# A change to a kernel

A Trainium2 kernel in raw Bass. Each change is traced through the code before it is run; then its result is given, and at the end why.

## The inputs

From the reference program:

~~~python
kernel_name = 'mk_seq_preln_d1_jaxref_r4_00af31'
~~~

The reference program's inputs, by name, type and shape:

~~~text
L0_attn_x: float32 [4, 2048, 256]
L0_attn_Wq: float32 [256, 256]
L0_attn_bq: float32 [256]
L0_attn_Wk: float32 [256, 256]
L0_attn_bk: float32 [256]
L0_attn_Wv: float32 [256, 256]
L0_attn_bv: float32 [256]
L0_attn_Wo: float32 [256, 256]
L0_attn_bo: float32 [256]
L0_ffn_W_r: float32 [256, 256]
L0_ffn_W_k: float32 [256, 256]
L0_ffn_W_v: float32 [256, 256]
L0_ffn_mu_r: float32 [256]
L0_ffn_mu_k: float32 [256]
~~~

## The kernel

This version passes the check below. Parts that the changes do not touch are left out, as marked.

~~~python
from contextlib import ExitStack
import concourse.bass as bass
from concourse import mybir
F32 = mybir.dt.float32
BF16 = mybir.dt.bfloat16
I32 = mybir.dt.int32
ALU = mybir.AluOpType
ACT = mybir.ActivationFunctionType
AX = mybir.AxisListType
P = 128
B, N, C, H = 4, 2048, 256, 16
D = C // H
KH = C // P
TB = 512
TT = TB // P
BLOCKS = B * N // TB
BPB = N // TB
G = 4
UNITS = B * H // G
QB = N // TB
ITS = UNITS * QB
CH = N // P
KB = N // TB
PARTS = 3
PAIRS = ((0, 0), (1, 0), (2, 0), (0, 1), (1, 1), (0, 2))
SR = len(PAIRS) * D
MR = SR + PARTS
QRING = 4
SCALE = float(D) ** 0.5
EPS = 1e-5
RSQRT_SEED = float(0x5F3759DF)
DMA = 16
class Steps:
    CREDIT = 2
    def __init__(self, sem, names):
        self.sem, self.names = sem, names
    def start(self, eng):
        eng.sem_inc(self.sem, self.CREDIT * len(self.names))
    def done(self, ins):
        ins.then_inc(self.sem, 1)
    def done_alone(self, eng):
        eng.sem_inc(self.sem, 1)
    def value(self, block, name):
        return (block + self.CREDIT) * len(self.names) + self.names.index(name) + 1
    def wait(self, eng, block, name):
        eng.wait_ge(self.sem, self.value(block, name))
LN_STEPS = ([f"stats{t}" for t in range(TT)] + ["all stats"] + [f"meanvar{t}" for t in range(TT)] +
            ["eps", "shift", "seed"] + [f"newton{n}{s}" for n in range(3) for s in "abc"] +
            [f"norm{t}" for t in range(TT)])
def settle(eng, sem):
    eng.sem_inc(sem, 1)
# ... lines 52 to 65 left out
    last = "seed"
# ... lines 67 to 70 left out
        steps.done(dve.scalar_tensor_tensor(out=z, in0=t, scalar=-0.5, in1=ve, op0=ALU.mult, op1=ALU.mult))
        steps.wait(dve, blk, f"newton{n}b")
        steps.done(dve.scalar_tensor_tensor(out=y, in0=z, scalar=1.5, in1=y, op0=ALU.add, op1=ALU.mult))
        last = f"newton{n}c"
# ... lines 75 to 83 left out
def stage_project(nc, psum, x, wqT, wkT, wvT, bq, bk, q_d, k_d, v_d):
    with ExitStack() as ctx:
        def sb(name, shape, dt):
            return ctx.enter_context(nc.sbuf_tensor(name, shape, dt))
        def sem(name):
            return ctx.enter_context(nc.semaphore(name))
        ident = sb("p_ident", [P, P], F32)
# ... lines 91 to 114 left out
        PER_SLOT = 4 + 4
        x_v = x.rearrange("b (m t p) c -> (b m) p t c", p=P, t=TT)
        block = ctx.enter_context(nc.Block())
# ... lines 118 to 153 left out
        def _(pool):
            make_identity(pool, ident, s_id)
        @block.vector
        def _(dve):
            ln.start(dve)
            spl.start(dve)
            def norm(blk, s, turn):
                dve.wait_ge(s_x[s], DMA * (turn + 1))
                layernorm(dve, ln, blk, x_sb[s], xn[s], stats, mv, work)
            def pair(turn, last):
                for s in range(2):
                    blk = turn * 2 + s
                    if not (last and s):
                        norm(blk + 1, 1 - s, turn + s)
                    for j, (n, h) in enumerate(jobs):
                        av.wait(dve, blk, f"part0_{n}{h}")
                        spl.done(dve.tensor_tensor(rest[s][:, j, :], full[s][:, j, :],
                                                   parts[s][:, j, 0, :], ALU.subtract))
                        spl.wait(dve, blk, f"rest_{n}{h}")
                        spl.done(dve.tensor_copy(parts[s][:, j, 1, :], rest[s][:, j, :]))
                        spl.wait(dve, blk, f"part1_{n}{h}")
                        spl.done(dve.tensor_tensor(parts[s][:, j, 2, :], rest[s][:, j, :],
                                                   parts[s][:, j, 1, :], ALU.subtract))
            norm(0, 0, 0)
            with dve.Fori(0, BLOCKS // 2 - 1) as turn:
                pair(turn, False)
            pair(BLOCKS // 2 - 1, True)
# ... lines 181 to 186 left out
            def turned(blk, s):
                ln.wait(te, blk, f"norm{TT - 1}")
                for h in range(KH):
                    for t in range(TT):
                        m = te.transpose(psum[:, h, t * P:(t + 1) * P], xn[s][:, t, h * P:(h + 1) * P],
                                         ident[:, :])
                    pt.done(m)
# ... lines 194 to 221 left out
            def keep_turned(blk, s):
                for h in range(KH):
                    pt.wait(ac, blk, f"turned{h}")
                    act.done(ac.copy(xnT[s][:, h, :], psum[:, h, :]))
# ... lines 226 to 245 left out
def stage_attend(nc, psum, q_d, k_d, v_d, num_d, den_d):
    LEAD = CH + 4
    AHEAD = LEAD - CH
    ST, O, SP, TR = 0, 4, 5, 7
    with ExitStack() as ctx:
        def sb(name, shape, dt):
            return ctx.enter_context(nc.sbuf_tensor(name, shape, dt))
        def sem(name):
            return ctx.enter_context(nc.semaphore(name))
        ks = sb("a_ks", [MR, 2, G, N], BF16)
        qs = sb("a_qs", [MR, QRING, G * TB], BF16)
# ... lines 257 to 260 left out
        ident = sb("a_ident", [P, P], BF16)
        mx = sb("a_mx", [P, G * TT, KB], F32)
        m = sb("a_m", [P, G * TT], F32)
        m_rest = sb("a_mrest", [P, G * TT], F32)
        m_parts = sb("a_mparts", [P, PARTS, G * TT], BF16)
        m_rows = sb("a_mrows", [PARTS * G * TT, P], BF16)
# ... lines 267 to 274 left out
        s_sp = sem("a_s_sp")
        s_mx = sem("a_s_mx")
        s_ch = sem("a_s_ch")
        s_mt = sem("a_s_mt")
        s_mc = sem("a_s_mc")
        s_mr = sem("a_s_mr")
        s_pv = sem("a_s_pv")
        s_oe = sem("a_s_oe")
        s_out = sem("a_s_out")
        s_te, s_sp_gate = sem("a_s_te"), sem("a_s_gate")
        K_INC, Q_INC, V_INC = DMA * len(PAIRS), DMA * len(PAIRS), DMA
        M_INC, OUT_INC = DMA * PARTS, DMA * 2 * G
        CHAIN = 5
        block = ctx.enter_context(nc.Block())
        @block.sync
        def _(sp):
            def load_k(piece):
                dst = ks[:, (piece // G) % 2, piece % G, :]
                for r, (_, a) in enumerate(PAIRS):
                    sp.dma_start(dst[r * D:(r + 1) * D, :],
                                 k_d[piece // H, (piece // (H // KH)) % KH, a,
                                     bass.ds((piece % (H // KH)) * D, D), :]).then_inc(s_k, DMA)
# ... lines 297 to 305 left out
                sp.dma_start(v_in[:, (piece // G) % 2, bass.ds(c, CH // G), :],
                             v_d[piece // G, :, bass.ds(c, CH // G), :]).then_inc(s_v, DMA)
            def rows(it):
                sp.wait_ge(s_mc, it + 1)
                settle(sp, s_sp_gate)
                for a in range(PARTS):
                    sp.dma_start(qs[SR + a:SR + a + 1, it % QRING, :].rearrange("o (n p) -> o n p", p=P),
                                 m_rows[a * G * TT:(a + 1) * G * TT, :]).then_inc(s_mr, DMA)
# ... lines 314 to 321 left out
            def body(it, k, q):
                sp.wait_ge(s_st, it * 2 * CH + 1)
                sp.wait_ge(s_vc, it * CH + CH)
                settle(sp, s_sp_gate)
                if k:
                    load_k(it + G)
                    load_v(it + G)
                else:
                    sp.sem_inc(s_k, K_INC)
                    sp.sem_inc(s_v, V_INC)
                if q:
                    load_q(it + QRING - 1)
                else:
                    sp.sem_inc(s_q, Q_INC)
                if not isinstance(it, int) or it + 1 < ITS:
                    rows(it + 1)
                sp.wait_ge(s_k, K_INC * (it + G + 1))
                settle(sp, s_sp_gate)
                sp.wait_ge(s_v, V_INC * (it + G + 1))
                settle(sp, s_sp_gate)
                sp.wait_ge(s_q, Q_INC * (it + QRING))
                settle(sp, s_sp_gate)
                out(it)
            sp.sem_inc(s_out, DMA)
            for n in range(G):
                load_k(n)
                if n < QRING - 1:
                    load_q(n)
# ... lines 350 to 359 left out
        def _(pool):
            make_identity(pool, ident, s_id)
            pool.wait_ge(s_id, 2)
            pool.memset(v_st[:, :, :, :], 0.0).then_inc(s_one, 1)
            pool.wait_ge(s_one, 1)
            pool.memset(v_st[:, :, :, D:D + 1], 1.0).then_inc(s_one, 1)
            for u in range(2):
                pool.wait_ge(s_one, 2 + u)
                pool.memset(ks[SR:MR, u, :, :], 1.0).then_inc(s_one, 1)
            pool.wait_ge(s_one, 4)
            def copy_v(it, c):
                pool.tensor_copy(v_st[:, c, :, 0:D],
                                 v_in[:, (it // QB) % 2, c, :].rearrange("p (g d) -> p g d", g=G)
                                 ).then_inc(s_vc, 1)
            pool.wait_ge(s_v, V_INC * G)
            for c in range(CH):
                copy_v(0, c)
            with pool.Fori(0, ITS - 1) as it:
                for c in range(CH):
                    if c in (0, CH - CH // G):
                        pool.wait_ge(s_v, V_INC * (it + G + (c > 0)))
                    pool.wait_ge(s_pv, it * CH + c + 3)
                    copy_v(it + 1, c)
        @block.scalar
        def _(ac):
            ac.sem_inc(s_exp, 2)
            ac.sem_inc(s_oe, 1)
            with ac.Fori(0, ITS) as it:
                for c in range(CH):
                    ac.wait_ge(s_pv, it * CH + c + 1)
                    for half in range(2):
                        ac.wait_ge(s_st, it * 2 * CH + 2 * c + half + 1)
                        ac.activation(p_sb[:, c % 2, 2 * half:2 * half + 2, :],
                                      psum[:, ST + 2 * half:ST + 2 * half + 2, :], ACT.Exp,
                                      scale=SCALE).then_inc(s_exp, 1)
                ac.wait_ge(s_pv, it * CH + CH + 2)
                ac.wait_ge(s_out, it * OUT_INC + DMA)
                ac.copy(o_sb[:, :], psum[:, O, :]).then_inc(s_oe, 1)
        def stream(it, c):
            late = c >= CH - AHEAD
            return it + 1 + late, (c + AHEAD) % CH, (LEAD + CH * it + c) * KB
        @block.vector
        def _(dve):
            def reduce(pair, tile):
                for kb in range(KB):
                    dve.wait_ge(s_sp, tile + kb + 1)
                    dve.tensor_reduce(mx[:, pair, kb:kb + 1], psum[:, SP + kb % 2, :], AX.X, ALU.max
                                      ).then_inc(s_mx, 1)
            def chain(blk, tiles):
                dve.wait_ge(s_mx, tiles)
                dve.tensor_reduce(m[:, :], mx[:, :, :], AX.X, ALU.max).then_inc(s_ch, 1)
                dve.wait_ge(s_ch, blk * CHAIN + 1)
                dve.wait_ge(s_mt, blk) if not isinstance(blk, int) or blk else None
                dve.tensor_scalar(m_parts[:, 0, :], m[:, :], -1.0, None, ALU.mult).then_inc(s_ch, 1)
                dve.wait_ge(s_ch, blk * CHAIN + 2)
                dve.scalar_tensor_tensor(out=m_rest[:, :], in0=m[:, :], scalar=-1.0, in1=m_parts[:, 0, :],
                                         op0=ALU.mult, op1=ALU.subtract).then_inc(s_ch, 1)
                dve.wait_ge(s_ch, blk * CHAIN + 3)
                dve.tensor_copy(m_parts[:, 1, :], m_rest[:, :]).then_inc(s_ch, 1)
                dve.wait_ge(s_ch, blk * CHAIN + 4)
                dve.tensor_tensor(m_parts[:, 2, :], m_rest[:, :], m_parts[:, 1, :], ALU.subtract
                                  ).then_inc(s_ch, 1)
            def keep_rows(blk):
                dve.wait_ge(s_mt, blk + 1)
                dve.wait_ge(s_mr, M_INC * blk) if not isinstance(blk, int) or blk else None
                dve.tensor_copy(m_rows[:, :], psum[0:PARTS * G * TT, TR, 0:P // 2].bitcast(BF16)
                                ).then_inc(s_mc, 1)
            def body(it, steps):
                for c in steps:
                    blk, pair, tile = stream(it, c)
                    reduce(pair, tile)
                    if pair == CH - 1:
                        chain(blk, tile + KB)
                    if pair == 1 and c:
                        keep_rows(it + 1)
            for pair in range(CH):
                reduce(pair, pair * KB)
            chain(0, CH * KB)
            keep_rows(0)
            for pair in range(AHEAD):
                reduce(pair, (CH + pair) * KB)
            with dve.Fori(0, ITS - 2) as it:
                body(it, range(CH))
            body(ITS - 2, range(CH - AHEAD))
            keep_rows(ITS - 1)
        @block.tensor
        def _(te):
            def scores(it, c, half):
                te.wait_ge(s_exp, it * 2 * CH + 2 * c + half + 1)
                for g in range(2 * half, 2 * half + 2):
                    mm = te.matmul(psum[:, ST + g, :], ks[0:MR, (it // QB) % 2, g, c * P:(c + 1) * P],
                                   qs[0:MR, it % QRING, g * TB:(g + 1) * TB], start=True, stop=True)
                mm.then_inc(s_st, 1)
            def peak(blk, pair, tile, kbs):
                for kb in kbs:
                    te.wait_ge(s_mx, tile + kb - 1) if not isinstance(tile, int) or tile + kb > 1 else None
                    te.matmul(psum[:, SP + kb % 2, :], qs[0:SR, blk % QRING, pair * P:(pair + 1) * P],
                              ks[0:SR, (blk // QB) % 2, pair // TT, kb * TB:(kb + 1) * TB],
                              start=True, stop=True).then_inc(s_sp, 1)
            def turn(blk):
                te.wait_ge(s_ch, CHAIN * (blk + 1))
                te.wait_ge(s_mc, blk) if not isinstance(blk, int) or blk else None
                settle(te, s_te)
                te.transpose(psum[0:PARTS * G * TT, TR, 0:P // 2].bitcast(BF16),
                             m_parts[:, :, :].rearrange("p a n -> p (a n)"), ident[:, :]).then_inc(s_mt, 1)
            def times_v(it, c):
                te.wait_ge(s_exp, it * 2 * CH + 2 * c + 4)
                te.wait_ge(s_vc, it * CH + c + 1)
                if c == 0:
                    te.wait_ge(s_oe, it + 1)
                for g in range(G):
                    mm = te.matmul(psum[32 * g:32 * g + 32, O, :], v_st[:, c, g, :],
                                   p_sb[:, c % 2, g, :], start=(c == 0), stop=(c == CH - 1))
                mm.then_inc(s_pv, 1)
            def body(it, steps):
                te.wait_ge(s_mr, M_INC * (it + 1))
                for c in range(CH):
                    blk, pair, tile = stream(it, c)
                    ahead = c < steps
                    if ahead and c == 0:
                        te.wait_ge(s_k, K_INC * (it + G))
                    if ahead and pair == 3 * TT:
                        te.wait_ge(s_k, K_INC * (it + G + 1))
                    if ahead and pair == 0:
                        te.wait_ge(s_q, Q_INC * (it + 3))
                    scores(it, c, 0)
                    if ahead:
                        peak(blk, pair, tile, (0,))
                    scores(it, c, 1)
                    if ahead:
                        peak(blk, pair, tile, (1,))
                    if c:
                        times_v(it, c - 1)
                    if ahead:
                        peak(blk, pair, tile, (2, 3))
                    if steps and c == CH - AHEAD:
                        turn(it + 1)
                times_v(it, CH - 1)
            te.sem_inc(s_pv, 2)
            te.wait_ge(s_id, 2)
            te.wait_ge(s_q, Q_INC)
            for n in range(G):
                te.wait_ge(s_k, K_INC * (n + 1))
                for pair in range(TT * n, TT * n + TT):
                    peak(0, pair, pair * KB, range(KB))
            te.wait_ge(s_one, 4)
            te.wait_ge(s_q, Q_INC * (QRING - 1))
            turn(0)
            for pair in range(AHEAD):
                peak(1, pair, (CH + pair) * KB, range(KB))
            with te.Fori(0, ITS - 2) as it:
                body(it, CH)
            body(ITS - 2, CH - AHEAD)
            body(ITS - 1, 0)
def stage_invert(nc, den_d, rden_d):
    W = H * B * N // P
    with ExitStack() as ctx:
        d = ctx.enter_context(nc.sbuf_tensor("i_den", [P, W], F32))
        r = ctx.enter_context(nc.sbuf_tensor("i_rden", [P, W], F32))
        s_in, s_r, s_o = (ctx.enter_context(nc.semaphore(f"i_s_{n}")) for n in ("in", "r", "out"))
        block = ctx.enter_context(nc.Block())
        @block.sync
        def _(sp):
            sp.dma_start(d[:, :], den_d.rearrange("h (a w) -> (h a) w", w=W)).then_inc(s_in, DMA)
            sp.wait_ge(s_r, 1)
            sp.dma_start(rden_d.rearrange("h (a w) -> (h a) w", w=W), r[:, :]).then_inc(s_o, DMA)
            sp.wait_ge(s_o, DMA)
        @block.vector
        def _(dve):
            dve.wait_ge(s_in, DMA)
            dve.reciprocal(r[:, :], d[:, :]).then_inc(s_r, 1)
def stage_mix(nc, psum, x, num_d, rden_d, bv, woT, bo, wrT, wkT, wvT, mu_r, mu_k, out):
    with ExitStack() as ctx:
        def sb(name, shape, dt):
            return ctx.enter_context(nc.sbuf_tensor(name, shape, dt))
        def sem(name):
            return ctx.enter_context(nc.semaphore(name))
        def two(name, shape):
            return [sb(f"m_{name}{s}", shape, F32) for s in range(2)]
        ident = sb("m_ident", [P, P], F32)
        w_sb = {n: sb(f"m_w{n}", [P, KH, C], F32) for n in "orkv"}
        col = {n: sb(f"m_{n}", [P, KH], F32) for n in ("bv", "mr", "mk")}
        bo_sb = sb("m_bo", [P, C], F32)
        x_sb, x1 = two("x", [P, TT, C]), two("x1", [P, TT, C])
        num, rden, hT = two("num", [P, KH, TB]), two("rden", [P, KH, TB]), two("hT", [P, KH, TB])
        xn = sb("m_xn", [P, TT, C], F32)
        xT = two("xT", [P, KH, TB + 1])
        diff = sb("m_diff", [P, KH, TB], F32)
        xr, xk = two("xr", [P, KH, TB]), two("xk", [P, KH, TB])
        kr, ka = sb("m_kr", [P, KH, TB], F32), sb("m_ka", [P, KH, TB], F32)
        gate = two("gate", [P, TT, C])
        y = two("y", [P, TT, C])
        stats = sb("m_stats", [P, TT, 6], F32)
        mv = sb("m_mv", [P, TT, 2], F32)
        work = sb("m_work", [P, 5, TT], F32)
        s_w, s_id, s_gate = sem("m_s_w"), sem("m_s_id"), sem("m_s_gate")
        s_in = [sem(f"m_s_in{s}") for s in range(2)]
        s_out = [sem(f"m_s_out{s}") for s in range(2)]
        HH = H // KH
        N_IN = (HH + 2) * KH
        ln = Steps(sem("m_s_ln"), ["x1"] + LN_STEPS)
        pf = Steps(sem("m_s_pf"), ["proj", "turned0", "turned1"])
        pb_ = Steps(sem("m_s_pb"), ["k", "r", "v"])
        gf = Steps(sem("m_s_gf"), ["h0", "h1", "xb"])
        gb = Steps(sem("m_s_gb"), ["sq", "y"])
        af = Steps(sem("m_s_af"), ["bias0", "bias1", "xT0", "xT1"])
        ab = Steps(sem("m_s_ab"), ["relu", "gate"])
        vb = Steps(sem("m_s_vb"), ["prev", "diff", "xk0", "xk1", "xr0", "xr1"])
        vy = Steps(sem("m_s_vy"), ["gated"])
        NW = 4 + 3 + 1
        x_v = x.rearrange("b (m t p) c -> (b m) p t c", p=P, t=TT)
        out_v = out.rearrange("b (m t p) c -> (b m) p t c", p=P, t=TT)
        block = ctx.enter_context(nc.Block())
        def turns(eng, front, back):
            def one(first, last):
                for n in range(BPB):
                    if not (last and n == BPB - 1):
                        front(first + n + 1, n + 1)
                    back(first + n, n)
            front(0, 0)
            with eng.Fori(0, B - 1) as seq:
                one(seq * BPB, False)
            one((B - 1) * BPB, True)
        def uses(blk):
            return blk // 2
        @block.sync
        def _(sp):
            for n, src in (("o", woT), ("r", wrT), ("k", wkT), ("v", wvT)):
                sp.dma_start(w_sb[n][:, :, :], src.rearrange("(k p) n -> p k n", p=P)).then_inc(s_w, DMA)
            for n, src in (("bv", bv), ("mr", mu_r), ("mk", mu_k)):
                sp.dma_start(col[n][:, :], src).then_inc(s_w, DMA)
            sp.dma_start(bo_sb[:, :], bo.rearrange("(o c) -> o c", o=1).to_broadcast([P, C])
                         ).then_inc(s_w, DMA)
            def front(blk, n):
                s = n % 2
                gf.wait(sp, blk - 2, "xb")
                ln.wait(sp, blk - 2, "x1")
                settle(sp, s_gate)
                tok = bass.ds(blk * TB, TB)
                for k in range(KH):
                    sp.dma_start(num[s][:, k, :], num_d[k * P:(k + 1) * P, tok]).then_inc(s_in[s], DMA)
                    for h in range(HH):
                        sp.dma_start(rden[s][h * D:(h + 1) * D, k, :],
                                     rden_d[k * HH + h:k * HH + h + 1, tok].to_broadcast([D, TB])
                                     ).then_inc(s_in[s], DMA)
                    sp.dma_start(x_sb[s][:, 2 * k:2 * k + 2, :], x_v[blk, :, 2 * k:2 * k + 2, :]
                                 ).then_inc(s_in[s], DMA)
            def back(blk, n):
                gb.wait(sp, blk, "y")
                settle(sp, s_gate)
                sp.dma_start(out_v[blk, :, :, :], y[n % 2][:, :, :]).then_inc(s_out[n % 2], DMA)
            for s in range(2):
                sp.sem_inc(s_out[s], DMA)
            def ahead(blk, n):
                if not (isinstance(blk, int) and blk + 2 >= BLOCKS):
                    front(blk + 2, n)
                back(blk, n)
            front(0, 0)
            front(1, 1)
            with sp.Fori(0, B - 1) as seq:
                for n in range(BPB):
                    ahead(seq * BPB + n, n)
            for n in range(BPB):
                ahead((B - 1) * BPB + n, n)
            for s in range(2):
                sp.wait_ge(s_out[s], DMA * (BLOCKS // 2 + 1))
        @block.gpsimd
        def _(pool):
            gf.start(pool)
            gb.start(pool)
            make_identity(pool, ident, s_id)
            pool.wait_ge(s_w, DMA * NW)
            def front(blk, n):
                s = n % 2
                pool.wait_ge(s_in[s], DMA * N_IN * (uses(blk) + 1))
                for k in range(KH):
                    pf.wait(pool, blk - 2, "proj")
                    gf.done(pool.tensor_tensor(hT[s][:, k, :], num[s][:, k, :], rden[s][:, k, :], ALU.mult))
                gf.done(pool.tensor_tensor(x_sb[s][:, :, :], x_sb[s][:, :, :],
                                           bo_sb[:, :].unsqueeze(1).to_broadcast([P, TT, C]), ALU.add))
            def back(blk, n):
                s = n % 2
                ab.wait(pool, blk, "relu")
                pb_.wait(pool, blk - 1, "v")
                gb.done(pool.tensor_tensor(ka[:, :, :], kr[:, :, :], kr[:, :, :], ALU.mult))
                vy.wait(pool, blk, "gated")
                gb.done(pool.tensor_tensor(y[s][:, :, :], y[s][:, :, :], x1[s][:, :, :], ALU.add))
            turns(pool, front, back)
        @block.scalar
        def _(ac):
            af.start(ac)
            ab.start(ac)
            ac.wait_ge(s_w, DMA * NW)
            def front(blk, n):
                s = n % 2
                for k in range(KH):
                    gf.wait(ac, blk, f"h{k}")
                    af.done(ac.activation(hT[s][:, k, :], hT[s][:, k, :], ACT.Identity,
                                          bias=col["bv"][:, k:k + 1]))
                for k in range(KH):
                    pf.wait(ac, blk, f"turned{k}")
                    vb.wait(ac, blk - 1, "prev")
                    af.done(ac.copy(xT[s][:, k, 1:TB + 1], psum[:, 2 + k, :]))
            def back(blk, n):
                s = n % 2
                pb_.wait(ac, blk, "k")
                gb.wait(ac, blk - 1, "sq")
                ab.done(ac.activation(kr[:, :, :], psum[:, 4:6, :], ACT.Relu))
                pb_.wait(ac, blk, "r")
                vy.wait(ac, blk - 2, "gated")
                ab.done(ac.activation(gate[s][:, :, :].rearrange("p t c -> p (t c)"),
                                      psum[:, 6:8, :].rearrange("p a c -> p (a c)"), ACT.Sigmoid))
            turns(ac, front, back)
        @block.vector
        def _(dve):
            for steps in (ln, vb, vy):
                steps.start(dve)
            dve.wait_ge(s_w, DMA * NW)
            def front(blk, n):
                s = n % 2
                pf.wait(dve, blk, "proj")
                gf.wait(dve, blk, "xb")
                gb.wait(dve, blk - 2, "y")
                ln.done(dve.tensor_tensor(x1[s][:, :, :].rearrange("p t c -> p (t c)"),
                                          psum[:, 0:2, :].rearrange("p a c -> p (a c)"),
                                          x_sb[s][:, :, :].rearrange("p t c -> p (t c)"), ALU.add))
                ln.wait(dve, blk, "x1")
                pf.wait(dve, blk - 1, "turned1")
                layernorm(dve, ln, blk, x1[s], xn, stats, mv, work)
                af.wait(dve, blk, "xT1")
                if n % BPB == 0:
                    vb.done(dve.memset(xT[s][:, :, 0:1], 0.0))
                else:
                    vb.done(dve.tensor_copy(xT[s][:, :, 0:1], xT[1 - s][:, :, TB:TB + 1]))
                vb.wait(dve, blk, "prev")
                vb.done(dve.tensor_tensor(diff[:, :, :], xT[s][:, :, 1:TB + 1], xT[s][:, :, 0:TB],
                                          ALU.subtract))
                vb.wait(dve, blk, "diff")
                pb_.wait(dve, blk - 2, "r")
                for name, dst, mu in (("xk", xk, "mk"), ("xr", xr, "mr")):
                    for k in range(KH):
                        vb.done(dve.scalar_tensor_tensor(out=dst[s][:, k, :], in0=diff[:, k, :],
                                                         scalar=col[mu][:, k:k + 1], in1=xT[s][:, k, 0:TB],
                                                         op0=ALU.mult, op1=ALU.add))
            def back(blk, n):
                s = n % 2
                pb_.wait(dve, blk, "v")
                ab.wait(dve, blk, "gate")
                dve.wait_ge(s_out[s], DMA * (uses(blk) + 1))
                vy.done(dve.tensor_tensor(y[s][:, :, :].rearrange("p t c -> p (t c)"),
                                          psum[:, 4:6, :].rearrange("p a c -> p (a c)"),
                                          gate[s][:, :, :].rearrange("p t c -> p (t c)"), ALU.mult))
            turns(dve, front, back)
        @block.tensor
        def _(te):
            pf.start(te)
            pb_.start(te)
            te.wait_ge(s_w, DMA * NW)
            te.wait_ge(s_id, 2)
            def by_token(bank, lhsT, w, steps):
                for t in range(TT):
                    for k in range(KH):
                        mm = te.matmul(psum[:, bank + t // 2, (t % 2) * C:(t % 2 + 1) * C],
                                       lhsT[:, k, t * P:(t + 1) * P], w[:, k, :],
                                       start=(k == 0), stop=(k == KH - 1))
                steps.done(mm)
            def proj(blk, n):
                af.wait(te, blk, "bias1")
                ln.wait(te, blk - 1, "x1")
                by_token(0, hT[n % 2], w_sb["o"], pf)
            def turned(blk, n):
                ln.wait(te, blk, f"norm{TT - 1}")
                af.wait(te, blk - 1, "xT1")
                for h in range(KH):
                    for t in range(TT):
                        mm = te.transpose(psum[:, 2 + h, t * P:(t + 1) * P], xn[:, t, h * P:(h + 1) * P],
                                          ident[:, :])
                    pf.done(mm)
            def products(blk, n):
                s = n % 2
                vb.wait(te, blk, "xk1")
                vy.wait(te, blk - 1, "gated")
                for h in range(KH):
                    for k in range(KH):
                        mm = te.matmul(psum[:, 4 + h, :], w_sb["k"][:, k, h * P:(h + 1) * P], xk[s][:, k, :],
                                       start=(k == 0), stop=(k == KH - 1))
                pb_.done(mm)
                vb.wait(te, blk, "xr1")
                ab.wait(te, blk - 1, "gate")
                by_token(6, xr[s], w_sb["r"], pb_)
            def value(blk, n):
                gb.wait(te, blk, "sq")
                by_token(4, ka, w_sb["v"], pb_)
            pending = []
            def front(blk, n):
                proj(blk, n)
                if isinstance(blk, int) and blk == 0:
                    turned(blk, n)
                else:
                    pending.append((blk, n))
            def back(blk, n):
                products(blk, n)
                if pending:
                    turned(*pending.pop())
                value(blk, n)
            turns(te, front, back)
def build(nc, a):
    dram = nc.dram_tensor
    q_d = dram("q_parts", (BLOCKS, KH, PARTS, P, TB), BF16).ap()
    k_d = dram("k_parts", (B, KH, PARTS, P, N), BF16).ap()
    v_d = dram("v_rows", (UNITS, P, CH, G * D), F32).ap()
    num_d = dram("numerators", (C, B * N), F32).ap()
    den_d = dram("denominators", (H, B * N), F32).ap()
    rden_d = dram("inverse_denominators", (H, B * N), F32).ap()
    with nc.psum_tensor("psum", [P, 8, TB], F32) as psum:
        stage_project(nc, psum, a["x"], a["wqT"], a["wkT"], a["wvT"], a["bq"], a["bk"], q_d, k_d, v_d)
        stage_attend(nc, psum, q_d, k_d, v_d, num_d, den_d)
        stage_invert(nc, den_d, rden_d)
        stage_mix(nc, psum, a["x"], num_d, rden_d, a["bv"], a["woT"], a["bo"], a["fwrT"], a["fwkT"],
                  a["fwvT"], a["mu_r"], a["mu_k"], a["out"])
def kernel(L0_attn_x, L0_attn_Wq, L0_attn_bq, L0_attn_Wk, L0_attn_bk, L0_attn_Wv, L0_attn_bv,
           L0_attn_Wo, L0_attn_bo, L0_ffn_W_r, L0_ffn_W_k, L0_ffn_W_v, L0_ffn_mu_r, L0_ffn_mu_k):
# ... lines 782 to 784 left out
    turned = {"wqT": L0_attn_Wq, "wkT": L0_attn_Wk, "wvT": L0_attn_Wv, "woT": L0_attn_Wo,
              "fwrT": L0_ffn_W_r, "fwkT": L0_ffn_W_k, "fwvT": L0_ffn_W_v}
# ... lines 787 to 791 left out
    a = {n: nc.dram_tensor(n, w.shape, mybir.dt.from_np(w.dtype), kind="ExternalInput").ap()
         for n, w in arrays.items()}
    a["out"] = nc.dram_tensor("out", (B, N, C), F32, kind="ExternalOutput").ap()
# ... lines 795 to 797 left out
~~~

## The check

Each version is built for the chip and then run in the instruction-level simulator with its race detector on. The run must end, and the outputs must be finite and agree with the reference within bounds. A version can fail by a data race, a semaphore race, a deadlock, NaN or inf, wrong values, a read of memory that it has not written, or a refusal by the build. The simulator fills memory that was never written with NaN and refuses most reads of bytes that still belong to an earlier tile.

## Change 1, to the kernel above

~~~diff
--- before.py
+++ after.py
@@ -246,7 +246,10 @@
 def stage_attend(nc, psum, q_d, k_d, v_d, num_d, den_d):
     LEAD = CH + 4
     AHEAD = LEAD - CH
-    ST, O, SP, TR = 0, 4, 5, 7
+    ST, O, RING = 0, 4, 5
+    NRING, TURN_AT = 3, CH - AHEAD + 1
+    SLOTS = CH * KB + 2
+    FIRST = LEAD * KB + 2
     with ExitStack() as ctx:
         def sb(name, shape, dt):
             return ctx.enter_context(nc.sbuf_tensor(name, shape, dt))
@@ -275,8 +278,6 @@
         s_sp = sem("a_s_sp")
         s_mx = sem("a_s_mx")
         s_ch = sem("a_s_ch")
-        s_mt = sem("a_s_mt")
-        s_mc = sem("a_s_mc")
         s_mr = sem("a_s_mr")
         s_pv = sem("a_s_pv")
         s_oe = sem("a_s_oe")
@@ -285,6 +286,13 @@
         K_INC, Q_INC, V_INC = DMA * len(PAIRS), DMA * len(PAIRS), DMA
         M_INC, OUT_INC = DMA * PARTS, DMA * 2 * G
         CHAIN = 5
+        def stream(it, c):
+            late = c >= CH - AHEAD
+            return it + 1 + late, (c + AHEAD) % CH, c * KB + 2 * (c > TURN_AT)
+        def slot(it, n):
+            return FIRST + SLOTS * it + n, RING + (FIRST + n) % NRING
+        TURN = (TURN_AT + 1) * KB
+        BEFORE = range(-AHEAD, CH)
         block = ctx.enter_context(nc.Block())
         @block.sync
         def _(sp):
@@ -306,7 +314,7 @@
                 sp.dma_start(v_in[:, (piece // G) % 2, bass.ds(c, CH // G), :],
                              v_d[piece // G, :, bass.ds(c, CH // G), :]).then_inc(s_v, DMA)
             def rows(it):
-                sp.wait_ge(s_mc, it + 1)
+                sp.wait_ge(s_mx, NRING + slot(it - 1, TURN)[0] + 2)
                 settle(sp, s_sp_gate)
                 for a in range(PARTS):
                     sp.dma_start(qs[SR + a:SR + a + 1, it % QRING, :].rearrange("o (n p) -> o n p", p=P),
@@ -343,6 +351,7 @@
                 settle(sp, s_sp_gate)
                 out(it)
             sp.sem_inc(s_out, DMA)
+            sp.sem_inc(s_mr, DMA)
             for n in range(G):
                 load_k(n)
                 if n < QRING - 1:
@@ -395,21 +404,18 @@
                 ac.wait_ge(s_pv, it * CH + CH + 2)
                 ac.wait_ge(s_out, it * OUT_INC + DMA)
                 ac.copy(o_sb[:, :], psum[:, O, :]).then_inc(s_oe, 1)
-        def stream(it, c):
-            late = c >= CH - AHEAD
-            return it + 1 + late, (c + AHEAD) % CH, (LEAD + CH * it + c) * KB
         @block.vector
         def _(dve):
-            def reduce(pair, tile):
+            def reduce(it, pair, first):
                 for kb in range(KB):
-                    dve.wait_ge(s_sp, tile + kb + 1)
-                    dve.tensor_reduce(mx[:, pair, kb:kb + 1], psum[:, SP + kb % 2, :], AX.X, ALU.max
+                    n, bank = slot(it, first + kb)
+                    dve.wait_ge(s_sp, n + 1)
+                    dve.tensor_reduce(mx[:, pair, kb:kb + 1], psum[:, bank, :], AX.X, ALU.max
                                       ).then_inc(s_mx, 1)
-            def chain(blk, tiles):
-                dve.wait_ge(s_mx, tiles)
+            def chain(it, blk, first):
+                dve.wait_ge(s_mx, NRING + slot(it, first + KB)[0])
                 dve.tensor_reduce(m[:, :], mx[:, :, :], AX.X, ALU.max).then_inc(s_ch, 1)
                 dve.wait_ge(s_ch, blk * CHAIN + 1)
-                dve.wait_ge(s_mt, blk) if not isinstance(blk, int) or blk else None
                 dve.tensor_scalar(m_parts[:, 0, :], m[:, :], -1.0, None, ALU.mult).then_inc(s_ch, 1)
                 dve.wait_ge(s_ch, blk * CHAIN + 2)
                 dve.scalar_tensor_tensor(out=m_rest[:, :], in0=m[:, :], scalar=-1.0, in1=m_parts[:, 0, :],
@@ -419,29 +425,25 @@
                 dve.wait_ge(s_ch, blk * CHAIN + 4)
                 dve.tensor_tensor(m_parts[:, 2, :], m_rest[:, :], m_parts[:, 1, :], ALU.subtract
                                   ).then_inc(s_ch, 1)
-            def keep_rows(blk):
-                dve.wait_ge(s_mt, blk + 1)
-                dve.wait_ge(s_mr, M_INC * blk) if not isinstance(blk, int) or blk else None
-                dve.tensor_copy(m_rows[:, :], psum[0:PARTS * G * TT, TR, 0:P // 2].bitcast(BF16)
-                                ).then_inc(s_mc, 1)
+            def keep_rows(it):
+                n, bank = slot(it, TURN)
+                dve.wait_ge(s_sp, n + 2)
+                dve.wait_ge(s_mr, M_INC * (it + 1) + DMA)
+                dve.tensor_copy(m_rows[:, :], psum[0:PARTS * G * TT, bank, 0:P // 2].bitcast(BF16)
+                                ).then_inc(s_mx, 2)
             def body(it, steps):
                 for c in steps:
-                    blk, pair, tile = stream(it, c)
-                    reduce(pair, tile)
+                    blk, pair, first = stream(it, c)
+                    reduce(it, pair, first)
                     if pair == CH - 1:
-                        chain(blk, tile + KB)
-                    if pair == 1 and c:
-                        keep_rows(it + 1)
-            for pair in range(CH):
-                reduce(pair, pair * KB)
-            chain(0, CH * KB)
-            keep_rows(0)
-            for pair in range(AHEAD):
-                reduce(pair, (CH + pair) * KB)
+                        chain(it, blk, first)
+                    if c == TURN_AT:
+                        keep_rows(it)
+            body(-1, BEFORE)
             with dve.Fori(0, ITS - 2) as it:
                 body(it, range(CH))
             body(ITS - 2, range(CH - AHEAD))
-            keep_rows(ITS - 1)
+            keep_rows(ITS - 2)
         @block.tensor
         def _(te):
             def scores(it, c, half):
@@ -450,18 +452,21 @@
                     mm = te.matmul(psum[:, ST + g, :], ks[0:MR, (it // QB) % 2, g, c * P:(c + 1) * P],
                                    qs[0:MR, it % QRING, g * TB:(g + 1) * TB], start=True, stop=True)
                 mm.then_inc(s_st, 1)
-            def peak(blk, pair, tile, kbs):
+            def peak(it, c, kbs):
+                blk, pair, first = stream(it, c)
                 for kb in kbs:
-                    te.wait_ge(s_mx, tile + kb - 1) if not isinstance(tile, int) or tile + kb > 1 else None
-                    te.matmul(psum[:, SP + kb % 2, :], qs[0:SR, blk % QRING, pair * P:(pair + 1) * P],
+                    n, bank = slot(it, first + kb)
+                    te.wait_ge(s_mx, n + 1)
+                    te.matmul(psum[:, bank, :], qs[0:SR, blk % QRING, pair * P:(pair + 1) * P],
                               ks[0:SR, (blk // QB) % 2, pair // TT, kb * TB:(kb + 1) * TB],
                               start=True, stop=True).then_inc(s_sp, 1)
-            def turn(blk):
-                te.wait_ge(s_ch, CHAIN * (blk + 1))
-                te.wait_ge(s_mc, blk) if not isinstance(blk, int) or blk else None
+            def turn(it):
+                n, bank = slot(it, TURN)
+                te.wait_ge(s_ch, CHAIN * (it + 2))
+                te.wait_ge(s_mx, n + 1)
                 settle(te, s_te)
-                te.transpose(psum[0:PARTS * G * TT, TR, 0:P // 2].bitcast(BF16),
-                             m_parts[:, :, :].rearrange("p a n -> p (a n)"), ident[:, :]).then_inc(s_mt, 1)
+                te.transpose(psum[0:PARTS * G * TT, bank, 0:P // 2].bitcast(BF16),
+                             m_parts[:, :, :].rearrange("p a n -> p (a n)"), ident[:, :]).then_inc(s_sp, 2)
             def times_v(it, c):
                 te.wait_ge(s_exp, it * 2 * CH + 2 * c + 4)
                 te.wait_ge(s_vc, it * CH + c + 1)
@@ -472,9 +477,9 @@
                                    p_sb[:, c % 2, g, :], start=(c == 0), stop=(c == CH - 1))
                 mm.then_inc(s_pv, 1)
             def body(it, steps):
-                te.wait_ge(s_mr, M_INC * (it + 1))
+                te.wait_ge(s_mr, M_INC * (it + 1) + DMA)
                 for c in range(CH):
-                    blk, pair, tile = stream(it, c)
+                    blk, pair, _ = stream(it, c)
                     ahead = c < steps
                     if ahead and c == 0:
                         te.wait_ge(s_k, K_INC * (it + G))
@@ -484,51 +489,36 @@
                         te.wait_ge(s_q, Q_INC * (it + 3))
                     scores(it, c, 0)
                     if ahead:
-                        peak(blk, pair, tile, (0,))
+                        peak(it, c, (0,))
                     scores(it, c, 1)
                     if ahead:
-                        peak(blk, pair, tile, (1,))
+                        peak(it, c, (1,))
                     if c:
                         times_v(it, c - 1)
                     if ahead:
-                        peak(blk, pair, tile, (2, 3))
-                    if steps and c == CH - AHEAD:
-                        turn(it + 1)
+                        peak(it, c, (2, 3))
+                    if steps and c == TURN_AT:
+                        turn(it)
                 times_v(it, CH - 1)
             te.sem_inc(s_pv, 2)
+            te.sem_inc(s_mx, NRING)
             te.wait_ge(s_id, 2)
             te.wait_ge(s_q, Q_INC)
             for n in range(G):
                 te.wait_ge(s_k, K_INC * (n + 1))
                 for pair in range(TT * n, TT * n + TT):
-                    peak(0, pair, pair * KB, range(KB))
+                    peak(-1, pair - AHEAD, range(KB))
             te.wait_ge(s_one, 4)
             te.wait_ge(s_q, Q_INC * (QRING - 1))
-            turn(0)
-            for pair in range(AHEAD):
-                peak(1, pair, (CH + pair) * KB, range(KB))
+            for c in range(CH - AHEAD, CH):
+                peak(-1, c, range(KB))
+                if c == TURN_AT:
+                    turn(-1)
             with te.Fori(0, ITS - 2) as it:
                 body(it, CH)
             body(ITS - 2, CH - AHEAD)
             body(ITS - 1, 0)
-def stage_invert(nc, den_d, rden_d):
-    W = H * B * N // P
-    with ExitStack() as ctx:
-        d = ctx.enter_context(nc.sbuf_tensor("i_den", [P, W], F32))
-        r = ctx.enter_context(nc.sbuf_tensor("i_rden", [P, W], F32))
-        s_in, s_r, s_o = (ctx.enter_context(nc.semaphore(f"i_s_{n}")) for n in ("in", "r", "out"))
-        block = ctx.enter_context(nc.Block())
-        @block.sync
-        def _(sp):
-            sp.dma_start(d[:, :], den_d.rearrange("h (a w) -> (h a) w", w=W)).then_inc(s_in, DMA)
-            sp.wait_ge(s_r, 1)
-            sp.dma_start(rden_d.rearrange("h (a w) -> (h a) w", w=W), r[:, :]).then_inc(s_o, DMA)
-            sp.wait_ge(s_o, DMA)
-        @block.vector
-        def _(dve):
-            dve.wait_ge(s_in, DMA)
-            dve.reciprocal(r[:, :], d[:, :]).then_inc(s_r, 1)
-def stage_mix(nc, psum, x, num_d, rden_d, bv, woT, bo, wrT, wkT, wvT, mu_r, mu_k, out):
+def stage_mix(nc, psum, x, num_d, den_d, rden_d, bv, woT, bo, wrT, wkT, wvT, mu_r, mu_k, out):
     with ExitStack() as ctx:
         def sb(name, shape, dt):
             return ctx.enter_context(nc.sbuf_tensor(name, shape, dt))
@@ -549,20 +539,25 @@
         kr, ka = sb("m_kr", [P, KH, TB], F32), sb("m_ka", [P, KH, TB], F32)
         gate = two("gate", [P, TT, C])
         y = two("y", [P, TT, C])
+        W = H * B * N // P
+        den, inv = sb("m_den", [P, W], F32), sb("m_inv", [P, W], F32)
         stats = sb("m_stats", [P, TT, 6], F32)
         mv = sb("m_mv", [P, TT, 2], F32)
         work = sb("m_work", [P, 5, TT], F32)
         s_w, s_id, s_gate = sem("m_s_w"), sem("m_s_id"), sem("m_s_gate")
+        s_den, s_inv, s_rden = sem("m_s_den"), sem("m_s_inv"), sem("m_s_rden")
         s_in = [sem(f"m_s_in{s}") for s in range(2)]
         s_out = [sem(f"m_s_out{s}") for s in range(2)]
         HH = H // KH
         N_IN = (HH + 2) * KH
         ln = Steps(sem("m_s_ln"), ["x1"] + LN_STEPS)
-        pf = Steps(sem("m_s_pf"), ["proj", "turned0", "turned1"])
+        pf = Steps(sem("m_s_pf"), ["proj"])
+        pf_t = Steps(sem("m_s_pt"), ["turned0", "turned1"])
         pb_ = Steps(sem("m_s_pb"), ["k", "r", "v"])
         gf = Steps(sem("m_s_gf"), ["h0", "h1", "xb"])
         gb = Steps(sem("m_s_gb"), ["sq", "y"])
-        af = Steps(sem("m_s_af"), ["bias0", "bias1", "xT0", "xT1"])
+        af = Steps(sem("m_s_af"), ["bias0", "bias1"])
+        at = Steps(sem("m_s_at"), ["xT0", "xT1"])
         ab = Steps(sem("m_s_ab"), ["relu", "gate"])
         vb = Steps(sem("m_s_vb"), ["prev", "diff", "xk0", "xk1", "xr0", "xr1"])
         vy = Steps(sem("m_s_vy"), ["gated"])
@@ -570,20 +565,20 @@
         x_v = x.rearrange("b (m t p) c -> (b m) p t c", p=P, t=TT)
         out_v = out.rearrange("b (m t p) c -> (b m) p t c", p=P, t=TT)
         block = ctx.enter_context(nc.Block())
-        def turns(eng, front, back):
-            def one(first, last):
+        def turns(eng, turn):
+            with eng.Fori(0, B - 1) as seq:
                 for n in range(BPB):
-                    if not (last and n == BPB - 1):
-                        front(first + n + 1, n + 1)
-                    back(first + n, n)
-            front(0, 0)
-            with eng.Fori(0, B - 1) as seq:
-                one(seq * BPB, False)
-            one((B - 1) * BPB, True)
+                    turn(seq * BPB + n, n)
+            for n in range(BPB):
+                turn((B - 1) * BPB + n, n)
+        def there(blk):
+            return not isinstance(blk, int) or blk < BLOCKS
         def uses(blk):
             return blk // 2
         @block.sync
         def _(sp):
+            flat = "h (a w) -> (h a) w"
+            sp.dma_start(den[:, :], den_d.rearrange(flat, w=W)).then_inc(s_den, DMA)
             for n, src in (("o", woT), ("r", wrT), ("k", wkT), ("v", wvT)):
                 sp.dma_start(w_sb[n][:, :, :], src.rearrange("(k p) n -> p k n", p=P)).then_inc(s_w, DMA)
             for n, src in (("bv", bv), ("mr", mu_r), ("mk", mu_k)):
@@ -610,17 +605,16 @@
                 sp.dma_start(out_v[blk, :, :, :], y[n % 2][:, :, :]).then_inc(s_out[n % 2], DMA)
             for s in range(2):
                 sp.sem_inc(s_out[s], DMA)
-            def ahead(blk, n):
-                if not (isinstance(blk, int) and blk + 2 >= BLOCKS):
-                    front(blk + 2, n)
+            def turn(blk, n):
+                if there(blk + 3):
+                    front(blk + 3, n + 3)
                 back(blk, n)
-            front(0, 0)
-            front(1, 1)
-            with sp.Fori(0, B - 1) as seq:
-                for n in range(BPB):
-                    ahead(seq * BPB + n, n)
-            for n in range(BPB):
-                ahead((B - 1) * BPB + n, n)
+            sp.wait_ge(s_inv, 1)
+            sp.dma_start(rden_d.rearrange(flat, w=W), inv[:, :]).then_inc(s_rden, DMA)
+            sp.wait_ge(s_rden, DMA)
+            for n in range(3):
+                front(n, n)
+            turns(sp, turn)
             for s in range(2):
                 sp.wait_ge(s_out[s], DMA * (BLOCKS // 2 + 1))
         @block.gpsimd
@@ -637,30 +631,34 @@
                     gf.done(pool.tensor_tensor(hT[s][:, k, :], num[s][:, k, :], rden[s][:, k, :], ALU.mult))
                 gf.done(pool.tensor_tensor(x_sb[s][:, :, :], x_sb[s][:, :, :],
                                            bo_sb[:, :].unsqueeze(1).to_broadcast([P, TT, C]), ALU.add))
-            def back(blk, n):
+            def turn(blk, n):
                 s = n % 2
                 ab.wait(pool, blk, "relu")
                 pb_.wait(pool, blk - 1, "v")
                 gb.done(pool.tensor_tensor(ka[:, :, :], kr[:, :, :], kr[:, :, :], ALU.mult))
+                if there(blk + 2):
+                    front(blk + 2, n + 2)
                 vy.wait(pool, blk, "gated")
                 gb.done(pool.tensor_tensor(y[s][:, :, :], y[s][:, :, :], x1[s][:, :, :], ALU.add))
-            turns(pool, front, back)
+            for n in range(2):
+                front(n, n)
+            turns(pool, turn)
         @block.scalar
         def _(ac):
-            af.start(ac)
-            ab.start(ac)
+            for steps in (af, at, ab):
+                steps.start(ac)
             ac.wait_ge(s_w, DMA * NW)
-            def front(blk, n):
-                s = n % 2
+            def add_bias(blk, n):
                 for k in range(KH):
                     gf.wait(ac, blk, f"h{k}")
-                    af.done(ac.activation(hT[s][:, k, :], hT[s][:, k, :], ACT.Identity,
+                    af.done(ac.activation(hT[n % 2][:, k, :], hT[n % 2][:, k, :], ACT.Identity,
                                           bias=col["bv"][:, k:k + 1]))
+            def keep_turned(blk, n):
                 for k in range(KH):
-                    pf.wait(ac, blk, f"turned{k}")
+                    pf_t.wait(ac, blk, f"turned{k}")
                     vb.wait(ac, blk - 1, "prev")
-                    af.done(ac.copy(xT[s][:, k, 1:TB + 1], psum[:, 2 + k, :]))
-            def back(blk, n):
+                    at.done(ac.copy(xT[n % 2][:, k, 1:TB + 1], psum[:, 2 + k, :]))
+            def turn(blk, n):
                 s = n % 2
                 pb_.wait(ac, blk, "k")
                 gb.wait(ac, blk - 1, "sq")
@@ -669,11 +667,20 @@
                 vy.wait(ac, blk - 2, "gated")
                 ab.done(ac.activation(gate[s][:, :, :].rearrange("p t c -> p (t c)"),
                                       psum[:, 6:8, :].rearrange("p a c -> p (a c)"), ACT.Sigmoid))
-            turns(ac, front, back)
+                if there(blk + 1):
+                    keep_turned(blk + 1, n + 1)
+                if there(blk + 2):
+                    add_bias(blk + 2, n + 2)
+            add_bias(0, 0)
+            keep_turned(0, 0)
+            add_bias(1, 1)
+            turns(ac, turn)
         @block.vector
         def _(dve):
             for steps in (ln, vb, vy):
                 steps.start(dve)
+            dve.wait_ge(s_den, DMA)
+            dve.reciprocal(inv[:, :], den[:, :]).then_inc(s_inv, 1)
             dve.wait_ge(s_w, DMA * NW)
             def front(blk, n):
                 s = n % 2
@@ -684,9 +691,9 @@
                                           psum[:, 0:2, :].rearrange("p a c -> p (a c)"),
                                           x_sb[s][:, :, :].rearrange("p t c -> p (t c)"), ALU.add))
                 ln.wait(dve, blk, "x1")
-                pf.wait(dve, blk - 1, "turned1")
+                pf_t.wait(dve, blk - 1, "turned1")
                 layernorm(dve, ln, blk, x1[s], xn, stats, mv, work)
-                af.wait(dve, blk, "xT1")
+                at.wait(dve, blk, "xT1")
                 if n % BPB == 0:
                     vb.done(dve.memset(xT[s][:, :, 0:1], 0.0))
                 else:
@@ -709,11 +716,16 @@
                 vy.done(dve.tensor_tensor(y[s][:, :, :].rearrange("p t c -> p (t c)"),
                                           psum[:, 4:6, :].rearrange("p a c -> p (a c)"),
                                           gate[s][:, :, :].rearrange("p t c -> p (t c)"), ALU.mult))
-            turns(dve, front, back)
+            def turn(blk, n):
+                if there(blk + 1):
+                    front(blk + 1, n + 1)
+                back(blk, n)
+            front(0, 0)
+            turns(dve, turn)
         @block.tensor
         def _(te):
-            pf.start(te)
-            pb_.start(te)
+            for steps in (pf, pf_t, pb_):
+                steps.start(te)
             te.wait_ge(s_w, DMA * NW)
             te.wait_ge(s_id, 2)
             def by_token(bank, lhsT, w, steps):
@@ -729,12 +741,12 @@
                 by_token(0, hT[n % 2], w_sb["o"], pf)
             def turned(blk, n):
                 ln.wait(te, blk, f"norm{TT - 1}")
-                af.wait(te, blk - 1, "xT1")
+                at.wait(te, blk - 1, "xT1")
                 for h in range(KH):
                     for t in range(TT):
                         mm = te.transpose(psum[:, 2 + h, t * P:(t + 1) * P], xn[:, t, h * P:(h + 1) * P],
                                           ident[:, :])
-                    pf.done(mm)
+                    pf_t.done(mm)
             def products(blk, n):
                 s = n % 2
                 vb.wait(te, blk, "xk1")
@@ -750,19 +762,16 @@
             def value(blk, n):
                 gb.wait(te, blk, "sq")
                 by_token(4, ka, w_sb["v"], pb_)
-            pending = []
-            def front(blk, n):
-                proj(blk, n)
-                if isinstance(blk, int) and blk == 0:
-                    turned(blk, n)
-                else:
-                    pending.append((blk, n))
-            def back(blk, n):
+            def turn(blk, n):
+                if there(blk + 1):
+                    proj(blk + 1, n + 1)
                 products(blk, n)
-                if pending:
-                    turned(*pending.pop())
+                if there(blk + 1):
+                    turned(blk + 1, n + 1)
                 value(blk, n)
-            turns(te, front, back)
+            proj(0, 0)
+            turned(0, 0)
+            turns(te, turn)
 def build(nc, a):
     dram = nc.dram_tensor
     q_d = dram("q_parts", (BLOCKS, KH, PARTS, P, TB), BF16).ap()
@@ -774,8 +783,7 @@
     with nc.psum_tensor("psum", [P, 8, TB], F32) as psum:
         stage_project(nc, psum, a["x"], a["wqT"], a["wkT"], a["wvT"], a["bq"], a["bk"], q_d, k_d, v_d)
         stage_attend(nc, psum, q_d, k_d, v_d, num_d, den_d)
-        stage_invert(nc, den_d, rden_d)
-        stage_mix(nc, psum, a["x"], num_d, rden_d, a["bv"], a["woT"], a["bo"], a["fwrT"], a["fwkT"],
+        stage_mix(nc, psum, a["x"], num_d, den_d, rden_d, a["bv"], a["woT"], a["bo"], a["fwrT"], a["fwkT"],
                   a["fwvT"], a["mu_r"], a["mu_k"], a["out"])
 def kernel(L0_attn_x, L0_attn_Wq, L0_attn_bq, L0_attn_Wk, L0_attn_bk, L0_attn_Wv, L0_attn_bv,
            L0_attn_Wo, L0_attn_bo, L0_ffn_W_r, L0_ffn_W_k, L0_ffn_W_v, L0_ffn_mu_r, L0_ffn_mu_k):
~~~

### Trace

1. Hunks in the diff's order.
- Constants: `ST, O, RING = 0, 4, 5`, `NRING, TURN_AT = 3, CH - AHEAD + 1`, `SLOTS`, `FIRST`. PSUM banks 5, 6 and 7 become one ring.
- `s_mt` and `s_mc` go. `stream`, `slot`, `TURN` and `BEFORE` arrive.
- `rows(it)` waits on `s_mx`. SP adds 16 to `s_mr` at the start.
- DVE: `reduce`, `chain` and `keep_rows` take slots. `keep_rows` adds 2 to `s_mx`.
- TE: `peak` and `turn` take slots. The transpose adds 2 to `s_sp`. TE adds 3 to `s_mx` at the start. The turn moves from `c == CH - AHEAD` to `c == TURN_AT`.
- `stage_invert` is folded into `stage_mix` with `m_den`, `m_inv`, `s_den`, `s_inv`, `s_rden`.
- `pf` splits off `pf_t`, and `af` splits off `at`. All five queues in the mix stage get new turn orders, and SP loads three blocks ahead.
- `build` drops the `stage_invert` call and passes `den_d`.

2. Numbers. CH = 16, KB = 4, AHEAD = 4, UNITS = 16, QB = 4, ITS = 64. LEAD = 20, TURN_AT = 13, SLOTS = 66, FIRST = 82, TURN = 56. `slot(it, n)` gives 82 + 66·it + n and bank 5 + (82 + n) % 3. Since 66 % 3 = 0, dropping `it` from the bank is exact. `slot(-1, -16)` is 0, and `slot(-1, 65)` is 81, directly before `slot(0, 0)` = 82. Within a full iteration c = 13 uses n = 52..55, the turn 56 and 57, c = 14 starts at 58, and c = 15 ends at 65.

3. Is the ring safe around the two-wide turn? Iteration -1: slot 71 is the last peak of c = 13. The turn is slot 72, in bank 5, and `te.wait_ge(s_mx, n + 1)` asks for 73. With the credit of 3 that means 70 drained slots, so slot 69, the former user of bank 5, is drained. Slot 74 is in bank 7, whose last user was 71, and its wait for 75 means 72 drained. Slot 75 returns to bank 5 and waits for 76. The value is 75 before `keep_rows` and 77 after it, so the copy has finished. PSUM collisions are per bank and quadrant by the Trainium skill's PSUM page, and this wait keeps PE off the bank being read. The ring closes.

4. Does dropping `s_mt` expose `m_parts`? The chain at c = 11 rewrites it. DVE ran the previous `keep_rows` first, which holds `dve.wait_ge(s_sp, n + 2)`, so the previous transpose has completed. In the other direction `turn(it)` waits `s_ch` for CHAIN·(it + 2), and the chain's block is it + 1, so five increments per block match. That wait closes it.

5. `chain(-1, 0, 44)` waits `s_mx` for 3 + slot(-1, 48) = 67, exactly the credit plus 64 reductions. TE's credit precedes its first peak, and DVE adds only after `s_sp`, so no other mix of increments meets it. `rows(0)` waits for 3 + 72 + 2 = 77, which only `keep_rows(-1)` reaches. The call site for `rows(0)` is in left out lines.

6. `s_mr`: the credit is 16 and each `rows` adds 48. `keep_rows(-1)` waits for 16, `keep_rows(0)` for 64. TE `body(0, CH)` waits for 64, which means `rows(0)` landed in full. The shift by DMA is consistent.

7. Middle trip, it = 30. Base is 82 + 1980 = 2062. TE issues c = 0..13 as slots 2062..2117, then the turn 2118 and 2119, then 2120..2127. DVE drains in the same order. The turn waits for 2119 and `s_mx` reaches up to 3 + 2118 = 2121 before it. No stall.

8. Last trips. `with te.Fori(0, ITS - 2)` covers 0..61. Then `body(ITS - 2, CH - AHEAD)` is `body(62, 12)`. Base is 82 + 66·62 = 4174. `ahead = c < steps` holds for c = 0..11 only, so the peaks are n = 0..47, slots 4174..4221. The peaks of c = 12 and 13, n = 48..55, are not issued. Does the turn still fire? `if steps and c == TURN_AT` is true at c = 13, so `turn(62)` runs with n = 4174 + 56 = 4230.

9. What does that turn wait for? `te.wait_ge(s_mx, n + 1)` is a wait for 4231. DVE runs `body(ITS - 2, range(CH - AHEAD))`, whose last reduction is slot 4221. The total is the credit 3 plus 4222 slots, or 4225. This count includes each earlier two-slot turn, since `keep_rows` adds 2. So `s_mx` stands at 4225, six short.

10. Can DVE supply the missing six? Its next instruction group is `keep_rows(ITS - 2)`, which first holds `dve.wait_ge(s_sp, n + 2)`, a wait for 4232. `s_sp` is at 4222, and the transpose that would add 2 is behind TE's wait. Even with it the value would be only 4224, still below 4232. The printed code has no skip of slots 48..55, and the other engines only wait on these two semaphores in the printed lines. TE and DVE therefore wait for ever.

11. Do others follow? SP `rows(63)` needs 3 + 4230 + 2 = 4235 and stops too. TE never reaches `body(63, 0)`, so ScalarE stops on `s_st`. The attend block cannot end. The old code used a private bank and `s_mt`/`s_mc`, so its last turn did not depend on the tile count.

12. Mix stage. Who writes `inv` before the store? `dve.reciprocal` after `s_den`; SP waits `s_inv`, and waits `s_rden` for 16 before the first `rden_d` load, the completion wait that the Trainium skill's DMA page requires. `den_d` was written in the previous block; `out` is partly left out.

13. `front(blk + 3)` on SP waits for `xb` and `x1` of blk + 1, the last users of the same buffer pair. Pool's `front(blk + 2)` waits `proj` of blk before rewriting `hT`. TE `proj(blk + 1)` needs `bias1`, which ScalarE issued in turn blk - 1. DVE `front(blk + 1)` needs `xT1`, and ScalarE copies it after the gate of blk, whose `r` product comes before `turned(blk + 1)` on TE. No cycle appears. The 8 KiB added brings that stage to about 106 KiB per partition, far below 208 KiB.

14. Weighing. The ring arithmetic holds for trips -1 to 61. At trip 62 the turn keeps its slot number while eight peaks before it are absent, so both counters fall short on every schedule. That precedes anything in the mix stage. The forecast is a hang in the attend stage.

Verdict before the run: it deadlocks (chance of passing: 3 in 100).

### Result

The version deadlocked.

~~~text
DeadlockException: Deadlock detected!
simulate(): machine quiescent with 6 timeline(s) still parked — deadlock:
  Core 0: PE waits for DVE, DVE waits for PE.
  The program has branches, so an instruction said to be still to come may never run.
  Core 0: PE is stuck at I-4220 (EventSemaphore, just before kernel.py:468): a_s_mx (Sem122) is 4225 and must be >= 4231. DVE I-2563 (TensorCopy, kernel.py:432) would add 2, but comes 1 instruction after I-2562, where DVE is stuck.
  Core 0: DVE is stuck at I-2562 (EventSemaphore, just before kernel.py:432): a_s_sp (Sem121) is 4222 and must be >= 4232. PE I-4221 (Matmult, kernel.py:468) would add 2, but comes 1 instruction after I-4220, where PE is stuck.
  Core 0: ACT is stuck at I-1957 (Activation, kernel.py:401): a_s_st (Sem119) is 2012 and must be >= 2013. PE I-4224 (Matmult, kernel.py:452) would add 1, but comes 3 instructions after I-4220, where PE is stuck; 35 more instructions would add to it.
  Core 0: SP is stuck at I-1521 (EventSemaphore, just before kernel.py:320): a_s_mx (Sem122) is 4225 and must be >= 4235. DVE I-2563 (TensorCopy, kernel.py:432) would add 2, but comes 1 instruction after I-2562, where DVE is stuck.
  Core 0: PL is stuck at I-6804 (FusedRegOps, just before kernel.py:380): a_s_pv (Sem125) is 1007 and must be >= 1008. PE I-4233 (Matmult, kernel.py:476) would add 1, but comes 10 instructions after I-4220, where PE is stuck; 18 more instructions would add to it.
~~~

## Trying a fix

Steps 8 to 11 found it: PE's `a_s_mx` 4225 of 4231 and DVE's `a_s_sp` 4222 of 4232 lack the eight absent peaks. The repair must count them on both; doing so before the last `turn` also satisfies SP's 4235.

~~~diff
--- before.py
+++ after.py
@@ -499,4 +499,8 @@
                         peak(it, c, (2, 3))
                     if steps and c == TURN_AT:
+                        if not ahead:
+                            te.wait_ge(s_mx, NRING + slot(it, steps * KB)[0])
+                            te.sem_inc(s_sp, TURN - steps * KB)
+                            te.sem_inc(s_mx, TURN - steps * KB)
                         turn(it)
                 times_v(it, CH - 1)
~~~

At trip 62 TE waits for 4225, so every issued peak is reduced before either counter gains 8. Then `s_mx` is 4233, the transpose takes `s_sp` to 4232, and `keep_rows` takes `s_mx` to 4235. The new risk is the increment racing earlier waits, but it follows everything they counted. The mix stage now runs for the first time; its printed waits close, so a pass is likely. Chance of passing: 86 in 100.

The patched version passed the check.

The run confirms that the block ends with the eight absent slots counted, and that the folded mix stage passes in the simulator; the patched version was not run on a chip. The patch cures the fault. Counting the absent slots is one repair, not the only one as "must" has it: the waits of the last turn could also be numbered by the slots issued. For the transpose the added wait for 4225 orders little new, since the last `turn` already needs the chain that follows those reductions; but it is what keeps both increments of 8 behind those reductions. The ring and the mix changes stay whole, and no other printed place needs mending.

## Why change 1 failed

A slot number stands for a count of slots that have been used, so a fixed place in a trip holds only where the trip issues every slot before it or the absent ones are counted in another way. `TURN = (TURN_AT + 1) * KB` assumes 56, and the shortened trip issues 48.

Before the change, `s_mt` and `s_mc` counted turns alone, with a bank of their own.

By the code, the waits cannot be met on any schedule, so a chip would hang too (not run).

The trace in hindsight. The forecast was right; steps 8 to 10 decided it.

Step 1 is false in "All five queues in the mix stage get new turn orders": TE and DVE keep their order.

Step 11 is false in "TE never reaches `body(63, 0)`, so ScalarE stops on `s_st`": 2012 is 62·32 + 28, so ScalarE stops in trip 62, waiting for the scores of c = 14.

Step 13 is false in "about 106 KiB": the buffers held about 106 before the added 8, so the stage is near 114, still far below 208.

Step 5 left the call of `rows(0)` to left-out lines. The failing run ended before the mix stage; the patched version ran it and passed, which agrees with step 13's "No cycle appears".

To carry over. When separate counters are merged into one slot sequence, recount the shortened last trip: a fixed slot number must match the slots counted before it, whether issued or credited, on both the producer's and the consumer's semaphore.
